# A change to a kernel

A Trainium2 kernel in raw Bass. Each change is traced through the code before it is run; then its result is given, and at the end why.

## The inputs

From the reference program:

~~~python
kernel_name = 'mk_gnn_preln_d2_gnn_r32_00f11a'
~~~

The reference program's inputs, by name, type and shape:

~~~text
x: float32 [3125, 256]
src: int32 [53125]
dst: int32 [53125]
edge_attr_64: float32 [53125, 64]
edge_weight: float32 [53125]
L0_gnn_w1: float32 [64, 256]
L0_gnn_b1: float32 [256]
L0_gnn_w2: float32 [256, 256]
L0_gnn_b2: float32 [256]
L0_gnn_ln_w: float32 [256]
L0_gnn_ln_b: float32 [256]
L0_gnn_wq: float32 [256, 256]
L0_gnn_bq: float32 [256]
L0_gnn_wk: float32 [256, 256]
L0_gnn_bk: float32 [256]
L0_gnn_wv: float32 [256, 256]
L0_gnn_bv: float32 [256]
L0_gnn_wo: float32 [256, 256]
L0_gnn_bo: float32 [256]
L0_gnn_gate: float32 [1]
L1_gnn_W: float32 [256, 256]
L1_gnn_a_l: float32 [1, 4, 64]
L1_gnn_a_r: float32 [1, 4, 64]
~~~

## The kernel

This version passes the check below. Parts that the changes do not touch are left out, as marked.

~~~python
from contextlib import ExitStack
import numpy as np
import concourse.bass as bass
from concourse import mybir
# ... lines 5 to 10 stand in the diff
P = 128
EPS = 1e-5
BIG = 2.0 ** 100
SLOPE = 0.2
TINY = 1e-16
class Step:
    def __init__(self, k, u, unroll, total):
        self.k, self.u, self.unroll, self.total = k, u, unroll, total
    def back(self, d):
        return Step(self.k, self.u - d, self.unroll, self.total)
    @property
    def n(self):
        return self.k * self.unroll + self.u
    def real(self):
        return not isinstance(self.k, int) or 0 <= self.n < self.total
    def first(self, count):
        return isinstance(self.k, int) and self.n < count
    def slot(self, ring):
# ... lines 29 to 45 stand in the diff
    E, RBF = edge_attr_64.shape
    NH0 = 8
    HD0 = H // NH0
    _, NH1, HD1 = a_l.shape
    HE = HD1 + 1
    NT = -(-N // P)
    NLAST = N - (NT - 1) * P
    COLS = 16
    NBLK = -(-E // (P * COLS))
    CC = NBLK * COLS
    REST = E - (NBLK - 1) * P * COLS
    RP, RR = REST // COLS, REST % COLS
    QUADS = CC // 4
    GJ = 2
    GE = GJ * P
    NG = (E + NT * (GE - 1)) // GE
    NG = -(-NG // 4) * 4
    NS = NG * GE
    MINUSED = -(-E // GE)
    REC = H + 4
    KVX = 3 * H
    ROW1 = NH1 * HE + NH1
# ... lines 68 to 70 left out
    kvx_dram = nc.dram_tensor("node_kvx", [N, KVX], F32, kind="Internal").ap()
    row1_dram = nc.dram_tensor("node_row1", [N, ROW1], F32, kind="Internal").ap()
    with ExitStack() as ctx:
        def sb(name, shape, dt=F32):
            return ctx.enter_context(nc.sbuf_tensor(name, shape, dt))
        def sem(name):
            return ctx.enter_context(nc.semaphore(name))
# ... lines 78 to 90 left out
        bqkv = sb("bqkv", [P, KVX])
# ... lines 92 to 97 left out
        gate_bc = sb("gate_bc", [P, 1])
# ... lines 99 to 104 left out
        work = sb("work", [P, NT * CC + NT * CC // 2])
        oh = work[:, NT * CC:].bitcast(BF16).rearrange("p (b c) -> p b c", b=NT)
        rank = work[:, 0:NT * CC].rearrange("p (b c) -> p b c", b=NT)
        acc0 = work[:, 0:NT * H].rearrange("p (t n) -> p t n", t=NT)
        acc1 = work[:, NT * H:NT * (H + NH1 * HE)].rearrange("p (t n) -> p t n", t=NT)
        hl = sb("hl", [P, NT, NH1])
        hrmax = sb("hrmax", [P, NT, NH1])
        mrun = sb("mrun", [P, NT, NH1])
# ... lines 113 to 116 left out
        tot_i = sb("tot_i", [P, NT], I32)
        nch = sb("nch", [P, NT])
        gend = sb("gend", [P, NT])
        off = sb("off", [P, NT])
# ... lines 121 to 127 stand in the diff
        at = [0]
        def carve(n):
            v = arena[:, at[0]:at[0] + n]
# ... lines 131 to 137 stand in the diff
        rbfT = carve(2 * 2 * P).rearrange("p (s c e) -> p s c e", s=2, c=2)
        hidT = carve(2 * 4 * 2 * P).rearrange("p (s m h e) -> p s m h e", s=2, m=2, h=2)
        recA = carve(4 * 4 * REC).rearrange("p (s c n) -> p s c n", s=4, c=4)
        src_i = carve(CC).bitcast(I32)
        dst_i = carve(CC).bitcast(I32)
# ... lines 143 to 148 left out
        recB = carve(8 * GJ * REC).rearrange("p (s c n) -> p s c n", s=8, c=GJ)
        kvx_g = carve(4 * GJ * KVX).rearrange("p (s c n) -> p s c n", s=4, c=GJ)
        prod = carve(GJ * H).rearrange("p (c n) -> p c n", c=GJ)
        msgP = carve(2 * GJ * H).rearrange("p (s c n) -> p s c n", s=2, c=GJ)
        msgA = carve(2 * GJ * H).rearrange("p (s c n) -> p s c n", s=2, c=GJ)
# ... lines 154 to 161 left out
        row1_g = carve(8 * GJ * ROW1).rearrange("p (s c n) -> p s c n", s=8, c=GJ)
        msg1 = carve(2 * GJ * NH1 * HE).rearrange("p (s c n) -> p s c n", s=2, c=GJ)
# ... lines 164 to 174 left out
        sc = sb("sc", [P, 2, GJ, NH0])
        smax = sb("smax", [P, GJ])
        pe_ = sb("pe_", [P, 2, GJ, NH0])
        psum_ = sb("psum_", [P, GJ])
        prec = sb("prec", [P, GJ])
        attn = sb("attn", [P, GJ, NH0])
# ... lines 181 to 187 stand in the diff
        es = sb("es", [P, GJ, NH1])
        em = sb("em", [P, 2, GJ, NH1])
        ew = sb("ew", [P, 2, GJ, NH1])
        ps = ctx.enter_context(nc.psum_tensor("ps", [P, 8, 512], F32))
        tr = (ps[:, 0, 0:2 * P], ps[:, 7, 0:2 * P])
        S = {}
        def s(name):
            if name not in S:
                S[name] = sem(name)
            return S[name]
# ... lines 198 to 203 stand in the diff
        def _(sp):
            def chunks(w):
                return w.rearrange("(c p) n -> p c n", p=P)
# ... lines 207 to 221 left out
            for i, v in enumerate((bk, bv, bq)):
                sp.dma_start(bqkv[:, i * H:(i + 1) * H], row_bc(v, H)).then_inc(s("w_in"), 16)
# ... lines 224 to 231 left out
            with nc.allow_non_contiguous_dma(reason="256 values, once"):
                sp.dma_start(b1_sb[:, :], b1.rearrange("(c p) -> p c", p=P)).then_inc(s("w_in"), 16)
            sp.dma_start(gate_bc[:, :], row_bc(gate, 1)).then_inc(s("w_in"), 16)
            def store_kvx(st):
                i = st.n
# ... lines 237 to 245 stand in the diff
            sp.wait_ge(s("zg_ready"), 1)
            def zero_group(st):
                g = sp.value_load(zg_i[0:1, bass.ds(st.n, 1)], min_val=0, max_val=NG + NT - 1)
# ... lines 249 to 256 stand in the diff
                    sp.wait_ge(s("rbf_used"), 4 * st.n - 4)
                sp.dma_start(rbf[:, st.slot(2), :, :],
                             edge_attr_64[bass.ds(st.n * (P * COLS), P * COLS), :].rearrange(
                                 "(p j) n -> p j n", j=COLS)).then_inc(s(f"rbf_in{st.slot(2)}"), 16)
            run(sp, NBLK - 1, 2, 0, load_rbf)
# ... lines 262 to 269 left out
            for r in range(4):
                sp.wait_ge(s(f"scattered{r}"), 16 * 4 * (QUADS // 4))
            def load_rec(st):
                if not st.first(8):
                    sp.wait_ge(s("rec_used"), st.n - 7)
# ... lines 275 to 278 left out
            def store_row1(st):
                i = st.n
                sp.wait_ge(s("hr_ready"), i + 1)
                rows = NLAST if isinstance(i, int) and i == NT - 1 else P
# ... lines 283 to 285 left out
            def store_out(st):
                i = st.n
                sp.wait_ge(s("out_ready"), i + 1)
                rows = NLAST if isinstance(i, int) and i == NT - 1 else P
                sp.dma_start(out[bass.ds(i * P, rows), :], outb[0:rows, st.slot(2), :]).then_inc(
# ... lines 291 to 295 left out
        def _(pool):
# ... lines 297 to 301 left out
                      allow_small_or_imprecise_dtypes=True).then_inc(s("iota"), 1)
            pool.iota(row_no[:, :], [[0, 1]], base=1, channel_multiplier=1,
                      allow_small_or_imprecise_dtypes=True).then_inc(s("iota"), 1)
# ... lines 305 to 310 stand in the diff
            def residual(st):
                i = st.n
                pool.wait_ge(s("h_ready"), i + 1)
                alone(pool)
                pool.tensor_tensor(xs[:, bass.ds(i, 1), :].rearrange("p a n -> p (a n)"),
                                   xs[:, bass.ds(i, 1), :].rearrange("p a n -> p (a n)"),
                                   hq[:, bass.ds(i, 1), :].rearrange("p a n -> p (a n)"), ALU.add).then_inc(
                                       s("xh"), 1)
                pool.wait_ge(s("xh"), i + 1)
                alone(pool)
                pool.tensor_tensor(xs[:, bass.ds(i, 1), :].rearrange("p a n -> p (a n)"),
                                   xs[:, bass.ds(i, 1), :].rearrange("p a n -> p (a n)"),
                                   bo_bc[:, :], ALU.add).then_inc(s("xhb"), 1)
# ... lines 324 to 345 stand in the diff
                        rec_dram[:, :], bass.IndirectOffsetOnAxis(ap=idxA[:, st.slot(4), c:c + 1], axis=0),
                        recA[:, st.slot(4), c, :], None, bounds_check=NS - 1, oob_is_err=False).then_inc(
                            s(f"scattered{st.slot(4)}"), 16)
            run(pool, QUADS, 4, 2, scatter)
            pool.memset(acc0[:, :, :], 0.0).then_inc(s("acc_zero"), 1)
# ... lines 351 to 358 stand in the diff
                pool.wait_ge(s("idxB_ready"), st.n + 1)
                if not st.first(4):
                    pool.wait_ge(s("rec_used"), st.n - 3)
                    pool.wait_ge(s("msgA_ready"), st.n - 3)
                alone(pool)
                for j in range(GJ):
                    pool.indirect_dma_start(
                        kvx_g[:, st.slot(4), j, :], None, kvx_dram[:, :],
                        bass.IndirectOffsetOnAxis(ap=idxB[:, st.slot(4), j:j + 1], axis=0)).then_inc(
                            s(f"kvx_in{st.slot(4)}"), 16)
            run(pool, NG, 8, 0, gather0)
            pool.wait_ge(s("acc0_done"), NG)
            for r in range(2):
# ... lines 372 to 374 left out
                pool.memset(v.rearrange("p (h d) -> p h d", d=HE)[:, :, HD1:HE], 1.0).then_inc(s("row1_one"), 1)
            def products(st):
# ... lines 377 to 380 left out
                heads = row1[:, r, 0:NH1 * HE].rearrange("p (h d) -> p h d", d=HE)[:, :, 0:HD1]
# ... lines 382 to 407 left out
        def _(act):
# ... lines 409 to 411 left out
            def relu_h(st):
                i = st.n
                act.activation(hq[:, bass.ds(i, 1), :].rearrange("p a n -> p (a n)"),
                               xs[:, bass.ds(i, 1), :].rearrange("p a n -> p (a n)"), ACT.Relu,
                               bias=nmr[:, bass.ds(i, 1)], scale=rstd[:, bass.ds(i, 1)]).then_inc(s("h_ready"), 1)
# ... lines 417 to 425 left out
            run(act, NT, 2, 0, lambda st: copy_xnT(st) if st.real() else None)
            act.wait_ge(s("pos_ready"), 1)
            def mlp(st):
                if st.real():
# ... lines 430 to 435 stand in the diff
                    if not st.first(2):
                        act.wait_ge(s("row_mm"), 2 * st.n - 2)
                    for m in range(2):
# ... lines 439 to 445 stand in the diff
                for j in range(GJ):
                    act.activation(away[:, r, j, :], iota1[:, :], ACT.Abs, bias=srcB[:, st.slot(4), j:j + 1],
                                   scale=-1.0).then_inc(away_ready, 1)
# ... lines 449 to 451 left out
                act.activation(oneh[:, r8, :, :], away[:, r, :, :], ACT.Relu, bias=1.0, scale=-1.0).then_inc(made, 1)
            act.wait_ge(s("acc_zero"), 4)
            def layer0(st):
                e = st.back(4)
                if e.real():
                    act.wait_ge(s("sc_ready"), e.n + 1)
                    if not e.first(2):
                        act.wait_ge(s("attn"), e.n - 1)
                    r = e.slot(2)
                    act.activation(pe_[:, r, :, :], sc[:, r, :, :], ACT.Exp, scale=float(HD0) ** -0.5).then_inc(
                        s("exp0"), 1)
                if st.real():
                    r, r8 = st.slot(4), st.slot(8)
# ... lines 465 to 490 left out
            def node1(st):
# ... lines 492 to 503 left out
                if st.real():
# ... lines 505 to 508 left out
                    act.copy(h2c[:, r, :], ps[:, 1 + r, 0:H]).then_inc(s("h2c"), 1)
            run(act, NT, 2, 1, node1)
            act.wait_ge(s("meta_s"), NG)
            def layer1(st):
                e = st.back(6)
                if e.real():
                    act.wait_ge(s("em"), e.n + 1)
# ... lines 516 to 518 left out
                    act.activation(ew[:, r, :, :], em[:, r, :, :], ACT.Exp).then_inc(s("exp1"), 1)
                e = st.back(4)
                if e.real():
# ... lines 522 to 528 stand in the diff
                    if not st.first(4):
                        old = st.back(4)
                        act.wait_ge(s(f"row1_in{old.slot(8)}"), 32 * old.turn(8) + 32)
                    m = meta_s[:, bass.ds(st.n, 1), :, :].rearrange("p a c n -> p (a c) n")
# ... lines 533 to 536 left out
                if c.real():
                    r = c.slot(2)
                    act.wait_ge(s("oneh_tr1"), c.n + 1)
                    if not c.first(2):
                        act.wait_ge(s("hr_mm"), c.n - 1)
                    act.activation(pen[:, r, :], tr[r], ACT.Copy, bias=-BIG, scale=BIG).then_inc(s("pen"), 1)
                    if not c.first(4):
                        act.wait_ge(s("hm_mm"), c.n - 3)
# ... lines 545 to 548 left out
        def _(dve):
# ... lines 550 to 558 left out
            def tile(t, i):
                return t[:, bass.ds(i, 1), :].rearrange("p a n -> p (a n)")
            def stats(name, source, ready):
# ... lines 562 to 567 left out
                for i in range(NT):
                    ins = dve.bn_aggr(mv[:, i, :], st6[:, i, :])
                link(ins)
            def rstds(n):
                dve.tensor_scalar(rstd[:, :], mv[:, :, 1], EPS, None, ALU.add).then_inc(s(f"var{n}"), 1)
                dve.wait_ge(s(f"std{n}"), 1)
                link(dve.reciprocal(rstd[:, :], rstd[:, :]))
                dve.scalar_tensor_tensor(nmr[:, :], mv[:, :, 0], -1.0, rstd[:, :], ALU.mult, ALU.mult).then_inc(
# ... lines 576 to 582 left out
            rstds(2)
            dve.wait_ge(s("w_in"), 16 * 19)
# ... lines 585 to 604 stand in the diff
            link(dve.tensor_copy(tile_f[:, :], part_i[:, :]))
            link(dve.tensor_single_scalar(part_i[:, :], src_i[:, :], P - 1, ALU.bitwise_and))
            dve.tensor_scalar(meta_in[:, :, 1], part_i[:, :], 1.0, None, ALU.add).then_inc(s("meta_in"), 1)
            dve.tensor_copy(meta_in[:, :, 2], dst_i[:, :]).then_inc(s("meta_in"), 1)
            dve.tensor_copy(meta_in[:, :, 0], cut_in[:, :]).then_inc(s("meta_in"), 1)
            for b in range(NT):
                ins = dve.tensor_scalar(oh[:, b, :], tile_f[:, :], float(b), None, ALU.is_equal)
# ... lines 612 to 627 left out
            link(dve.tensor_tensor(zg_f[:, 0:NT], zg_f[:, 0:NT], spare, ALU.subtract))
            link(dve.tensor_tensor(zg_f[:, 0:NT], zg_f[:, 0:NT], keep, ALU.mult))
            dve.tensor_tensor(zg_i[:, :], zg_f[:, 0:NT], spare, ALU.add).then_inc(s("zg_ready"), 1)
            cmp = rank[:, :, 0:NG]
            for b in range(NT):
# ... lines 633 to 639 stand in the diff
                                             ALU.add, ALU.max)
            link(ins)
            link(dve.tensor_tensor(rank[:, :, :], rank[:, :, :], oh[:, :, :], ALU.mult))
            link(dve.reduce_sum(pos_f[:, :], rank.rearrange("p b c -> p c b"), axis=AX.X))
            link(dve.tensor_scalar(tile_f[:, :], tile_f[:, :], float(NT) - 0.5, SKIP, ALU.is_gt, ALU.mult))
            dve.scalar_tensor_tensor(pos_i[:, :], pos_f[:, :], -1.0, tile_f[:, :], ALU.add, ALU.add).then_inc(
                s("pos_ready"), 1)
            def mlp(st):
# ... lines 648 to 655 left out
                if st.real():
                    r = st.slot(4)
                    if not st.first(4):
                        dve.wait_ge(s(f"scattered{r}"), 64 * st.turn(4))
                    dve.tensor_copy(recA[:, r, :, H:REC], meta_in[:, bass.ds(st.n * 4, 4), :]).then_inc(
                        s("metaA_ready"), 1)
                    for t in range(2):
                        dve.wait_ge(s("row_mm"), 2 * st.n + t + 1)
                        dve.tensor_tensor(recA[:, r, 2 * t:2 * t + 2, 0:H],
                                          ps[:, 5 + t, :].rearrange("p (c n) -> p c n", c=2),
                                          b2_bc[:, :].unsqueeze(1).to_broadcast([P, 2, H]),
                                          ALU.add).then_inc(s("recA_ready"), 1)
            dve.wait_ge(s("meta_in"), 3)
            run(dve, QUADS, 4, 2, mlp)
# ... lines 670 to 731 stand in the diff
                dve.tensor_tensor(tile(xs, i), tile(xs, i), ps[:, 1 + st.slot(2), 0:H], ALU.add).then_inc(s("x1"), 1)
            run(dve, NT, 2, 0, lambda st: node1(st) if st.real() else None)
            stats("x1", xs, s("x1"))
            rstds(3)
            def node2(st):
# ... lines 737 to 747 left out
                dve.reduce_sum(tile(hl, i), hal[:, r, :].rearrange("p (h d) -> p h d", d=HD1), axis=AX.X).then_inc(
                    s("hl_ready"), 1)
                dve.reduce_sum(row1[:, r, NH1 * HE:ROW1], har[:, r, :].rearrange("p (h d) -> p h d", d=HD1),
# ... lines 751 to 828 stand in the diff
            link(dve.reciprocal(den[:, :, :], den[:, :, :]))
            def finish(st):
                i, r = st.n, st.slot(2)
                if not st.first(2):
                    dve.wait_ge(s(f"out_stored{r}"), 16 * st.turn(2))
                ob = outb[:, r, :]
                dve.tensor_tensor(ob.rearrange("p (h d) -> p h d", d=HD1),
                                  tile(acc1, i).rearrange("p (h d) -> p h d", d=HE)[:, :, 0:HD1],
                                  tile(den, i).unsqueeze(2).to_broadcast([P, NH1, HD1]), ALU.mult).then_inc(
                                      s("out_div"), 1)
                dve.wait_ge(s("out_div"), i + 1)
                dve.tensor_tensor(ob, ob, tile(xs, i), ALU.add).then_inc(s("out_ready"), 1)
            run(dve, NT, 2, 0, lambda st: finish(st) if st.real() else None)
        @block.tensor
        def _(pe):
# ... lines 844 to 848 left out
            def node0(st):
                if st.real():
                    i, r = st.n, st.slot(2)
# ... lines 852 to 858 stand in the diff
                    i, r = st.n, st.slot(2)
                    pe.wait_ge(s("xnT"), i + 1)
                    if not st.first(2):
                        pe.wait_ge(s("q_ready"), i - 1)
                    for c in range(2):
                        pe.matmul(ps[:, 1 + r, :], xnT[:, r, c, :], wqkv[:, c, 0:2 * H], start=c == 0, stop=c == 1)
                    for c in range(2):
# ... lines 866 to 872 stand in the diff
            pe.matmul(ps[:, 5, NT:2 * NT], upper[:, :], cnt[:, :], start=True, stop=True).then_inc(s("cnt_mm"), 1)
            pe.wait_ge(s("q_ready"), NT)
            pe.wait_ge(s("pos_ready"), 1)
            def mlp8(k2, u):
                st = Step(k2, u, 8, QUADS)
# ... lines 878 to 889 left out
            def mlp_rest(st):
                st1 = st.back(1)
                if st1.real():
# ... lines 893 to 896 left out
                    for m in range(2):
                        for half in range(2):
                            rows = slice(half * RBF, (half + 1) * RBF)
                            ins = pe.matmul(ps[:, 1 + 2 * r + half, m * 256:m * 256 + 256],
# ... lines 901 to 905 left out
                if st2.real():
                    n, r = st2.n, st2.slot(2)
                    pe.wait_ge(s("hidT"), 2 * n + 2)
                    for t in range(2):
                        if not st2.first(1):
                            pe.wait_ge(s("recA_ready"), 2 * n + t - 1)
                        for half in range(2):
                            for m in range(2):
                                ins = pe.matmul(ps[:, 5 + t, half * H:(half + 1) * H],
# ... lines 915 to 921 left out
            def one_hot_T(st, made, copied, done):
                n, r, r8 = st.n, st.slot(2), st.slot(8)
# ... lines 924 to 927 left out
            def layer0(st):
# ... lines 929 to 932 left out
                if c.real():
                    n, r, r8 = c.n, c.slot(2), c.slot(8)
                    pe.wait_ge(s("rec_used"), n + 1)
                    if not c.first(2):
                        pe.wait_ge(s("acc0_done"), n - 1)
                    for j in range(GJ):
                        pe.matmul(ps[:, 3 + r, 0:H], oneh[:, r8, j, :], msgP[:, r, j, :], start=j == 0, stop=False)
                    pe.wait_ge(s("msgA_ready"), n + 1)
                    for j in range(GJ):
                        ins = pe.matmul(ps[:, 3 + r, 0:H], oneh[:, r8, j, :], msgA[:, r, j, :], start=False,
                                        stop=j == GJ - 1)
                    ins.then_inc(s("agg0_ready"), 1)
# ... lines 945 to 951 stand in the diff
                    for j in range(GJ):
# ... lines 953 to 959 stand in the diff
                    if st.real():
                        i, r = st.n, st.slot(2)
                        if tr_ready is not None:
                            pe.wait_ge(tr_ready, i + 1)
                        if not st.first(2):
                            pe.wait_ge(copied, i - 1)
                        v = src_of(st)
                        transposes(r, v[0], v[1], tr_done)
                    st = st.back(1)
                    if st.real():
                        i, r = st.n, st.slot(2)
                        pe.wait_ge(copied, i + 1)
                        if not st.first(2):
                            pe.wait_ge(bank_free, i - 1)
                        for c in range(2):
                            ins = pe.matmul(ps[:, 1 + r, 0:H], aT[:, r, c, :], w[:, c, :], start=c == 0, stop=c == 1)
                        ins.then_inc(mm_done, 1)
# ... lines 977 to 982 left out
            body = proj(transpose_acc, None, s("aT"), s("a_tr"), wo_sb, s("wo_mm"), s("x1"))
# ... lines 984 to 988 left out
            def layer1(st):
# ... lines 990 to 993 left out
                if c.real():
                    n, r, r4 = c.n, c.slot(2), c.slot(4)
# ... lines 996 to 999 left out
                    for j in range(GJ):
                        ins = pe.matmul(ps[:, 3 + r, j * 8:j * 8 + 8], onehT4[:, r4, j, :],
# ... lines 1002 to 1004 left out
                if d.real():
                    n, r, r8 = d.n, d.slot(2), d.slot(8)
# ... lines 1007 to 1009 left out
                    for j in range(GJ):
                        ins = pe.matmul(ps[:, 5 + r, 0:NH1 * HE], oneh[:, r8, j, :], msg1[:, r, j, :],
# ... lines 1012 to 1014 left out
                if b.real():
                    n, r, r8 = b.n, b.slot(2), b.slot(8)
# ... lines 1017 to 1020 left out
                    for j in range(GJ):
# ... lines 1022 to 1025 left out
                        ins = pe.matmul(bank.rearrange("p (h e) -> p h e", h=NH1), ident_b[:, :],
# ... lines 1027 to 1055 left out
~~~

## The check

Each version is built for the chip and then run in the instruction-level simulator with its race detector on. The run must end, and the outputs must be finite and agree with the reference within bounds. A version can fail by a data race, a semaphore race, a deadlock, NaN or inf, wrong values, a read of memory that it has not written, or a refusal by the build. The simulator fills memory that was never written with NaN and refuses most reads of bytes that still belong to an earlier tile. The race detector takes semaphore waits and drains, with what follows from them, as order. Queue order serves between TensorE's matmuls and transposes, except in the row-tile case below; on another engine it does not order a compute instruction's write after an earlier compute instruction's read, whatever the distance. It also counts as data races, when nothing orders them, two engines on one PSUM bank and 32-partition quadrant, reads included; two matmuls from different row tiles of one tiling mode into one bank and quadrant; and two Pool instructions in which different Q7 cores both read or both write the same 16 partitions, the cores being counted from each operand's start partition. A wait on an engine's compute instruction covers its earlier compute instructions. Most reads of SBUF or PSUM bytes last written under another tensor's name are refused, padding included.

## Change 1, to the kernel above

~~~diff
--- before.py
+++ after.py
@@ -5,6 +5,8 @@
 ALU = mybir.AluOpType
 ACT = mybir.ActivationFunctionType
 AX = mybir.AxisListType
+DVE = mybir.EngineType.DVE
+PE = mybir.EngineType.PE
 F32 = mybir.dt.float32
 BF16 = mybir.dt.bfloat16
 I32 = mybir.dt.int32
@@ -29,17 +31,21 @@
         return self.u % ring
     def turn(self, ring):
         return self.k * (self.unroll // ring) + self.u // ring
-def run(eng, total, unroll, lag, body):
-    head = -(-(lag + max(unroll, 4)) // unroll) * unroll
-    tail = total // unroll * unroll
-    for t in range(min(head, tail)):
-        body(Step(t // unroll, t % unroll, unroll, total))
+def run(eng, total, unroll, lag, body, block=None):
+    head = min(-(-(lag + max(unroll, 4)) // unroll), total // unroll)
+    tail = total // unroll
+    def turn(k, steps):
+        if block is not None:
+            block(k)
+        for u in range(steps):
+            body(Step(k, u, unroll, total))
+    for k in range(head):
+        turn(k, unroll)
     if tail > head:
-        with eng.Fori(head // unroll, tail // unroll) as k:
-            for u in range(unroll):
-                body(Step(k, u, unroll, total))
-    for t in range(max(tail, min(head, tail)), total + lag):
-        body(Step(t // unroll, t % unroll, unroll, total))
+        with eng.Fori(head, tail) as k:
+            turn(k, unroll)
+    for k in range(tail, -(-(total + lag) // unroll)):
+        turn(k, min(unroll, total + lag - k * unroll))
 def gnn_kernel(nc, x, src, dst, edge_attr_64, edge_weight, w1, b1, w2, b2, ln_w, ln_b, wq, bq, wk, bk,
                wv, bv, wo, bo, gate, W, a_l, a_r, out):
     N, H = x.shape
@@ -121,7 +127,7 @@
         zg_f = sb("zg_f", [P, 3 * NT])
         zg_i = sb("zg_i", [P, NT], I32)
         gt_f = sb("gt_f", [P, NG])
-        gt_i = sb("gt_i", [P, NG], I32)
+        gt_i = sb("gt_i", [P, 8 + NG + 8], I32)
         meta_s = sb("meta_s", [P, NG, GJ, 2])
         arena_n = 13056
         arena = sb("arena", [P, arena_n])
@@ -131,7 +137,7 @@
             at[0] += n
             assert at[0] <= arena_n, at[0]
             return v
-        kvx_st = carve(2 * KVX).rearrange("p (s n) -> p s n", s=2)
+        kvx_st = carve(4 * KVX).rearrange("p (s n) -> p s n", s=4)
         xnT = carve(2 * H).rearrange("p (s c e) -> p s c e", s=2, c=2)
         at[0] = 0
         rbf = carve(2 * COLS * RBF).rearrange("p (s c n) -> p s c n", s=2, c=COLS)
@@ -181,7 +187,7 @@
         gmax = sb("gmax", [P, NH1])
         zz = sb("zz", [P, NH1])
         hm = sb("hm", [P, 4, 2 * NH1])
-        mdiff = sb("mdiff", [P, 2, NH1])
+        mdiff = sb("mdiff", [P, 8, NH1])
         mscale = sb("mscale", [P, 8, NH1])
         ez = sb("ez", [P, GJ, NH1])
         el = sb("el", [P, GJ, NH1])
@@ -198,6 +204,11 @@
         block = ctx.enter_context(nc.Block())
         def alone(eng):
             eng.sem_inc(s("waited_" + ("pool" if eng is nc.gpsimd else "dve")), 1)
+        def tiles_of(eng, k, lag):
+            _, values = nc.values_load_multi_w_load_instructions(
+                gt_i[0:1, bass.ds(k * 8 + (8 - lag), 8)], engines=(eng,), min_val=0, max_val=NT - 1,
+                skip_runtime_bounds_check_because="the table's values are bounded by the minimum with NT - 1")
+            return values
         def row_bc(v, n):
             return v.partition_broadcast(P)
         @block.sync
@@ -237,9 +248,9 @@
                 sp.wait_ge(s("xn_ready"), i + 1)
                 sp.wait_ge(s("kv_ready"), i + 1)
                 rows = NLAST if isinstance(i, int) and i == NT - 1 else P
-                sp.dma_start(kvx_dram[bass.ds(i * P, rows), :], kvx_st[0:rows, st.slot(2), :]).then_inc(
-                    s(f"kvx_out{st.slot(2)}"), 16)
-            run(sp, NT, 2, 0, lambda st: store_kvx(st) if st.real() else None)
+                sp.dma_start(kvx_dram[bass.ds(i * P, rows), :], kvx_st[0:rows, st.slot(4), :]).then_inc(
+                    s(f"kvx_out{st.slot(4)}"), 16)
+            run(sp, NT, 4, 0, lambda st: store_kvx(st) if st.real() else None)
             sp.wait_ge(s("const"), 3)
             sp.dma_start(rec_dram[MINUSED * GE:NS, :].rearrange("(g p j) n -> p g (j n)", p=P, j=GJ),
                          zrows[:, :].unsqueeze(1).to_broadcast([P, NG - MINUSED, GJ * REC])).then_inc(s("zeroed"), 16)
@@ -249,8 +260,8 @@
                 sp.dma_start(rec_dram[bass.ds(g * GE, GE), :].rearrange("(p j) n -> p (j n)", j=GJ),
                              zrows[:, :]).then_inc(s("zeroed"), 16)
             run(sp, NT, 1, 0, zero_group)
-            sp.wait_ge(s("kvx_out0"), 16 * (NT - NT // 2))
-            sp.wait_ge(s("kvx_out1"), 16 * (NT // 2))
+            for r in range(4):
+                sp.wait_ge(s(f"kvx_out{r}"), 16 * ((NT - r + 3) // 4))
             sp.wait_ge(s("q_ready"), NT)
             def load_rbf(st):
                 if not st.first(2):
@@ -305,6 +316,7 @@
             pool.iota(iota_g[:, :], [[1, NG]], base=0, channel_multiplier=0,
                       allow_small_or_imprecise_dtypes=True).then_inc(s("iota"), 1)
             pool.memset(ones[:, :], 1.0).then_inc(s("const"), 1)
+            pool.memset(gt_i[:, :], 0).then_inc(s("gt_fill"), 1)
             pool.memset(zrows[:, :], 0.0).then_inc(s("const"), 1)
             pool.memset(meta_in[:, :, :], 0.0).then_inc(s("const"), 1)
             pool.wait_ge(s("w_in"), 16 * 19)
@@ -324,22 +336,21 @@
             run(pool, NT, 1, 0, residual)
             def affine(st):
                 i = st.n
-                xn = kvx_st[:, st.slot(2), 2 * H:3 * H]
+                xn = kvx_st[:, st.slot(4), 2 * H:3 * H]
                 pool.wait_ge(s("xn_norm"), i + 1)
                 alone(pool)
                 pool.tensor_tensor(xn, xn, lnw_bc[:, :], ALU.mult).then_inc(s("xn_w"), 1)
                 pool.wait_ge(s("xn_w"), i + 1)
                 alone(pool)
                 pool.tensor_tensor(xn, xn, lnb_bc[:, :], ALU.add).then_inc(s("xn_ready"), 1)
-            run(pool, NT, 2, 0, lambda st: affine(st) if st.real() else None)
+            run(pool, NT, 4, 0, lambda st: affine(st) if st.real() else None)
             pool.wait_ge(s("zeroed"), 16 * (NT + 1))
             def scatter(st):
                 st = st.back(2)
                 if not st.real():
                     return
                 pool.wait_ge(s("idxA_ready"), st.n + 1)
-                pool.wait_ge(s("metaA_ready"), st.n + 1)
-                pool.wait_ge(s("recA_ready"), 2 * st.n + 2)
+                pool.wait_ge(s("rows_cut"), st.n + 1)
                 alone(pool)
                 for c in range(4):
                     pool.indirect_dma_start(
@@ -351,8 +362,8 @@
             pool.memset(acc1[:, :, :], 0.0).then_inc(s("acc_zero"), 1)
             pool.memset(hrmax[:, :, :], -BIG).then_inc(s("acc_zero"), 1)
             pool.memset(mrun[:, :, :], -BIG).then_inc(s("acc_zero"), 1)
-            pool.wait_ge(s("kvx_out0"), 16 * (NT - NT // 2))
-            pool.wait_ge(s("kvx_out1"), 16 * (NT // 2))
+            for r in range(4):
+                pool.wait_ge(s(f"kvx_out{r}"), 16 * ((NT - r + 3) // 4))
             for r in range(4):
                 pool.wait_ge(s(f"scattered{r}"), 16 * 4 * (QUADS // 4))
             def gather0(st):
@@ -430,6 +441,15 @@
                     if not st.first(4):
                         act.wait_ge(s(f"scattered{st.slot(4)}"), 64 * st.turn(4))
                     act.copy(idxA[:, st.slot(4), :], pos_i[:, bass.ds(st.n * 4, 4)]).then_inc(s("idxA_ready"), 1)
+                c = st.back(2)
+                if c.real():
+                    act.wait_ge(s("metaA_ready"), c.n + 1)
+                    for t in range(2):
+                        act.wait_ge(s("recA_ready"), 2 * c.n + t + 1)
+                        for i in (2 * t, 2 * t + 1):
+                            row = recA[:, c.slot(4), i, :]
+                            ins = act.activation(row[:, 0:H], row[:, 0:H], ACT.Copy, scale=row[:, H:H + 1])
+                    ins.then_inc(s("rows_cut"), 1)
                 st = st.back(1)
                 if st.real():
                     act.wait_ge(s("hid_mm"), st.n + 1)
@@ -439,7 +459,7 @@
                         bank = 1 + 2 * st.slot(2)
                         act.activation(hidT[:, st.slot(2), m, :, :], ps[:, bank:bank + 2, m * 256:m * 256 + 256],
                                        ACT.Silu, bias=b1_sb[:, m:m + 1]).then_inc(s("hidT"), 1)
-            run(act, QUADS, 4, 1, mlp)
+            run(act, QUADS, 4, 2, mlp)
             def one_hot(st, src_ready, away_ready, made, used):
                 n, r, r8 = st.n, st.slot(2), st.slot(8)
                 act.wait_ge(src_ready, n + 1)
@@ -522,7 +542,7 @@
                     act.wait_ge(s("mdiff"), e.n + 1)
                     if not e.first(8):
                         act.wait_ge(s("acc1_scaled"), e.n - 7)
-                    act.activation(mscale[:, e.slot(8), :], mdiff[:, e.slot(2), :], ACT.Exp).then_inc(
+                    act.activation(mscale[:, e.slot(8), :], mdiff[:, e.slot(8), :], ACT.Exp).then_inc(
                         s("mscale"), 1)
                 if st.real():
                     r = st.slot(4)
@@ -585,20 +605,20 @@
             dve.wait_ge(s("xh"), NT)
             def node0(st):
                 if st.real():
-                    i, r = st.n, st.slot(2)
-                    if not st.first(2):
-                        dve.wait_ge(s(f"kvx_out{r}"), 16 * st.turn(2))
+                    i, r = st.n, st.slot(4)
+                    if not st.first(4):
+                        dve.wait_ge(s(f"kvx_out{r}"), 16 * st.turn(4))
                     dve.tensor_scalar(kvx_st[:, r, 2 * H:3 * H], tile(hq, i), rstd[:, bass.ds(i, 1)],
                                       nmr[:, bass.ds(i, 1)], ALU.mult, ALU.add).then_inc(s("xn_norm"), 1)
-                st = st.back(1)
+                st = st.back(3)
                 if st.real():
                     i, r = st.n, st.slot(2)
                     dve.wait_ge(s("qkv_mm"), i + 1)
-                    dve.tensor_tensor(kvx_st[:, r, 0:2 * H], ps[:, 1 + r, :], bqkv[:, 0:2 * H], ALU.add).then_inc(
-                        s("kv_ready"), 1)
+                    dve.tensor_tensor(kvx_st[:, st.slot(4), 0:2 * H], ps[:, 1 + r, :], bqkv[:, 0:2 * H],
+                                      ALU.add).then_inc(s("kv_ready"), 1)
                     dve.tensor_tensor(tile(hq, i), ps[:, 3 + r, 0:H], bqkv[:, 2 * H:3 * H], ALU.add).then_inc(
                         s("q_ready"), 1)
-            run(dve, NT, 2, 1, node0)
+            run(dve, NT, 4, 3, node0)
             dve.wait_ge(s("edges_in"), 16 * 9)
             dve.wait_ge(s("const"), 3)
             link(dve.tensor_single_scalar(part_i[:, :], src_i[:, :], 7, ALU.arith_shift_right))
@@ -633,7 +653,8 @@
                 ins = dve.tensor_scalar(cmp[:, b, :], iota_g[:, :], gend[:, b:b + 1], None, ALU.is_ge)
             link(ins)
             link(dve.reduce_sum(gt_f[:, :], cmp.rearrange("p b g -> p g b"), axis=AX.X))
-            dve.tensor_scalar(gt_i[:, :], gt_f[:, :], float(NT - 1), None, ALU.min).then_inc(s("gt_ready"), 1)
+            dve.wait_ge(s("gt_fill"), 1)
+            dve.tensor_scalar(gt_i[:, 8:8 + NG], gt_f[:, :], float(NT - 1), None, ALU.min).then_inc(s("gt_ready"), 1)
             dve.wait_ge(s("gt_ready"), 1)
             for b in range(NT):
                 ins = dve.tensor_tensor_scan(rank[:, b, :], oh[:, b, :], oh[:, b, :], off[:, b:b + 1],
@@ -670,62 +691,61 @@
             dve.wait_ge(s("acc_zero"), 4)
             def heads(v):
                 return v.rearrange("p c (h d) -> p c h d", d=HD0)
+            tiles = {}
+            def tiles0(k):
+                tiles[7] = tiles_of(DVE, k, 7)
             def layer0(st):
-                a = st.back(3)
-                if a.real():
-                    r, r4, r8, n = a.slot(2), a.slot(4), a.slot(8), a.n
-                    dve.wait_ge(s("qe_ready"), n + 1)
-                    dve.wait_ge(s(f"kvx_in{r4}"), 32 * a.turn(4) + 32)
-                    dve.tensor_tensor(prod[:, :, :], ps[:, 1 + r, :].rearrange("p (c n) -> p c n", c=GJ),
-                                      kvx_g[:, r4, :, 0:H], ALU.mult).then_inc(s("qk"), 1)
-                    dve.wait_ge(s("qk"), n + 1)
-                    if not a.first(2):
-                        dve.wait_ge(s("exp0"), n - 1)
-                    dve.reduce_sum(sc[:, r, :, :], heads(prod), axis=AX.X).then_inc(s("qk_sum"), 1)
-                    dve.wait_ge(s(f"rec_in{r8}"), 16 * a.turn(8) + 16)
-                    dve.wait_ge(s("qk_sum"), n + 1)
-                    dve.tensor_tensor(sc[:, r, :, :], sc[:, r, :, :],
-                                      recB[:, r8, :, H:H + 1].to_broadcast([P, GJ, NH0]), ALU.mult).then_inc(
-                                          s("qk_cut"), 1)
-                    dve.wait_ge(s("qk_cut"), n + 1)
-                    dve.reduce_max(smax[:, :], sc[:, r, :, :], axis=AX.X).then_inc(s("qk_max"), 1)
-                    dve.wait_ge(s("qk_max"), n + 1)
-                    dve.tensor_tensor(sc[:, r, :, :], sc[:, r, :, :],
+                a, b, c = st.back(3), st.back(5), st.back(7)
+                if a.real():
+                    ra, na = a.slot(2), a.n
+                    dve.wait_ge(s("qe_ready"), na + 1)
+                    dve.wait_ge(s(f"kvx_in{a.slot(4)}"), 32 * a.turn(4) + 32)
+                    dve.tensor_tensor(prod[:, :, :], ps[:, 1 + ra, :].rearrange("p (c n) -> p c n", c=GJ),
+                                      kvx_g[:, a.slot(4), :, 0:H], ALU.mult).then_inc(s("qk"), 1)
+                if b.real():
+                    rb, nb = b.slot(2), b.n
+                    xn_b, v_b = kvx_g[:, b.slot(4), :, 2 * H:3 * H], kvx_g[:, b.slot(4), :, H:2 * H]
+                    if not b.first(2):
+                        dve.wait_ge(s("agg0_ready"), nb - 1)
+                    dve.tensor_tensor(msgP[:, rb, :, :], recB[:, b.slot(8), :, 0:H], xn_b, ALU.mult).then_inc(
+                        s("rec_used"), 1)
+                    dve.wait_ge(s("exp0"), nb + 1)
+                    dve.reduce_sum(psum_[:, :], pe_[:, rb, :, :], axis=AX.X).then_inc(s("psum"), 1)
+                if a.real():
+                    dve.wait_ge(s("qk"), na + 1)
+                    dve.reduce_sum(sc[:, ra, :, :], heads(prod), axis=AX.X).then_inc(s("qk_sum"), 1)
+                if b.real():
+                    dve.wait_ge(s("psum"), nb + 1)
+                    dve.reciprocal(prec[:, :], psum_[:, :]).then_inc(s("prec"), 1)
+                if c.real():
+                    acc = tile(acc0, tiles[7][st.u])
+                    dve.wait_ge(s("agg0_ready"), c.n + 1)
+                    dve.tensor_tensor(acc, acc, ps[:, 3 + c.slot(2), 0:H], ALU.add).then_inc(s("acc0_done"), 1)
+                if a.real():
+                    dve.wait_ge(s(f"rec_in{a.slot(8)}"), 16 * a.turn(8) + 16)
+                    dve.wait_ge(s("qk_sum"), na + 1)
+                    dve.tensor_tensor(sc[:, ra, :, :], sc[:, ra, :, :],
+                                      recB[:, a.slot(8), :, H:H + 1].to_broadcast([P, GJ, NH0]),
+                                      ALU.mult).then_inc(s("qk_cut"), 1)
+                if b.real():
+                    dve.wait_ge(s("prec"), nb + 1)
+                    dve.scalar_tensor_tensor(attn[:, :, :], pe_[:, rb, :, :], gate_bc[:, 0:1],
+                                             prec[:, :].unsqueeze(2).to_broadcast([P, GJ, NH0]),
+                                             ALU.mult, ALU.mult).then_inc(s("attn"), 1)
+                if a.real():
+                    dve.wait_ge(s("qk_cut"), na + 1)
+                    dve.reduce_max(smax[:, :], sc[:, ra, :, :], axis=AX.X).then_inc(s("qk_max"), 1)
+                if b.real():
+                    dve.wait_ge(s("attn"), nb + 1)
+                    dve.tensor_tensor(heads(msgA[:, rb, :, :]), heads(v_b),
+                                      attn[:, :, :].unsqueeze(3).to_broadcast([P, GJ, NH0, HD0]),
+                                      ALU.mult).then_inc(s("msgA_ready"), 1)
+                if a.real():
+                    dve.wait_ge(s("qk_max"), na + 1)
+                    dve.tensor_tensor(sc[:, ra, :, :], sc[:, ra, :, :],
                                       smax[:, :].unsqueeze(2).to_broadcast([P, GJ, NH0]), ALU.subtract).then_inc(
                                           s("sc_ready"), 1)
-                b = st.back(5)
-                if b.real():
-                    r, r4, r8, n = b.slot(2), b.slot(4), b.slot(8), b.n
-                    if not b.first(2):
-                        dve.wait_ge(s("agg0_ready"), n - 1)
-                    for j in range(GJ):
-                        ins = dve.scalar_tensor_tensor(msgP[:, r, j, :], recB[:, r8, j, 0:H],
-                                                       recB[:, r8, j, H:H + 1], kvx_g[:, r4, j, 2 * H:3 * H],
-                                                       ALU.mult, ALU.mult)
-                    ins.then_inc(s("rec_used"), 1)
-                    dve.wait_ge(s("exp0"), n + 1)
-                    dve.reduce_sum(psum_[:, :], pe_[:, r, :, :], axis=AX.X).then_inc(s("psum"), 1)
-                    dve.wait_ge(s("psum"), n + 1)
-                    dve.reciprocal(prec[:, :], psum_[:, :]).then_inc(s("prec"), 1)
-                    dve.wait_ge(s("prec"), n + 1)
-                    if not b.first(1):
-                        dve.wait_ge(s("msgA_ready"), n)
-                    dve.scalar_tensor_tensor(attn[:, :, :], pe_[:, r, :, :], gate_bc[:, 0:1],
-                                             prec[:, :].unsqueeze(2).to_broadcast([P, GJ, NH0]),
-                                             ALU.mult, ALU.mult).then_inc(s("attn"), 1)
-                    dve.wait_ge(s("attn"), n + 1)
-                    dve.tensor_tensor(heads(msgA[:, r, :, :]), heads(kvx_g[:, r4, :, H:2 * H]),
-                                      attn[:, :, :].unsqueeze(3).to_broadcast([P, GJ, NH0, HD0]),
-                                      ALU.mult).then_inc(s("msgA_ready"), 1)
-                c = st.back(7)
-                if c.real():
-                    t = dve.value_load(gt_i[0:1, bass.ds(c.n, 1)], min_val=0, max_val=NT - 1)
-                    dve.wait_ge(s("agg0_ready"), c.n + 1)
-                    if not c.first(1):
-                        dve.wait_ge(s("acc0_done"), c.n)
-                    dve.tensor_tensor(tile(acc0, t), tile(acc0, t), ps[:, 3 + c.slot(2), 0:H], ALU.add).then_inc(
-                        s("acc0_done"), 1)
-            run(dve, NG, 8, 7, layer0)
+            run(dve, NG, 8, 7, layer0, tiles0)
             def node1(st):
                 i = st.n
                 dve.wait_ge(s("wo_mm"), i + 1)
@@ -751,78 +771,69 @@
                                axis=AX.X).then_inc(s("hr_ready"), 1)
             run(dve, NT, 2, 0, lambda st: node2(st) if st.real() else None)
             dve.wait_ge(s("hl_ready"), NT)
+            def tiles1(k):
+                tiles[3] = tiles_of(DVE, k, 3)
+                tiles[8] = tiles_of(DVE, k, 8)
             def layer1(st):
-                a = st.back(3)
-                if a.real():
-                    n, r, r4 = a.n, a.slot(2), a.slot(4)
-                    t = dve.value_load(gt_i[0:1, bass.ds(n, 1)], min_val=0, max_val=NT - 1)
-                    dve.wait_ge(s("hr_mm"), n + 1)
-                    if not a.first(1):
-                        dve.wait_ge(s("hrmax"), n)
+                a, b, c, d = st.back(3), st.back(5), st.back(6), st.back(8)
+                if a.real():
+                    na, ta = a.n, tiles[3][st.u]
+                    m_a = hm[:, a.slot(4), NH1:2 * NH1]
+                    dve.wait_ge(s("hr_mm"), na + 1)
                     dve.tensor_reduce(gmax[:, :], ps[:, 1:3, :].rearrange(
                         "p j (h e) -> p h j e", h=NH1), AX.XY, ALU.max).then_inc(s("gmax"), 1)
-                    if not a.first(4):
-                        dve.wait_ge(s("hm_mm"), n - 3)
-                    dve.tensor_copy(hm[:, r4, 0:NH1], tile(hl, t)).then_inc(s("hm_hl"), 1)
-                    dve.wait_ge(s("gmax"), n + 1)
-                    dve.tensor_tensor(tile(hrmax, t), tile(hrmax, t), gmax[:, :], ALU.max).then_inc(s("hrmax"), 1)
-                    dve.wait_ge(s("hrmax"), n + 1)
-                    dve.tensor_tensor(zz[:, :], tile(hrmax, t), tile(hl, t), ALU.add).then_inc(s("zz"), 1)
-                    dve.wait_ge(s("zz"), n + 1)
-                    dve.scalar_tensor_tensor(hm[:, r4, NH1:2 * NH1], zz[:, :], SLOPE, zz[:, :],
-                                             ALU.mult, ALU.max).then_inc(s("hm_ready"), 1)
-                    dve.wait_ge(s("hm_ready"), n + 1)
-                    if not a.first(2):
-                        dve.wait_ge(s("mscale"), n - 1)
-                    if not a.first(1):
-                        dve.wait_ge(s("mrun"), n)
-                    dve.tensor_tensor(mdiff[:, r, :], tile(mrun, t), hm[:, r4, NH1:2 * NH1],
-                                      ALU.subtract).then_inc(s("mdiff"), 1)
-                    dve.wait_ge(s("mdiff"), n + 1)
-                    alone(dve)
-                    dve.tensor_copy(tile(mrun, t), hm[:, r4, NH1:2 * NH1]).then_inc(s("mrun"), 1)
-                d = st.back(8)
+                    dve.tensor_copy(hm[:, a.slot(4), 0:NH1], tile(hl, ta)).then_inc(s("hm_hl"), 1)
+                if b.real():
+                    nb, rb = b.n, b.slot(2)
+                    hme = ps[:, 3 + rb, 0:2 * GJ * NH1].rearrange("p (c n) -> p c n", c=GJ)
+                    dve.wait_ge(s("hm_mm"), nb + 1)
+                    dve.tensor_tensor(ez[:, :, :], hme[:, :, 0:NH1], row1_g[:, b.slot(8), :, NH1 * HE:ROW1],
+                                      ALU.add).then_inc(s("ez"), 1)
+                if a.real():
+                    dve.wait_ge(s("gmax"), na + 1)
+                    dve.tensor_tensor(tile(hrmax, ta), tile(hrmax, ta), gmax[:, :], ALU.max).then_inc(s("hrmax"), 1)
+                if b.real():
+                    dve.wait_ge(s("ez"), nb + 1)
+                    dve.scalar_tensor_tensor(el[:, :, :], ez[:, :, :], SLOPE, ez[:, :, :], ALU.mult,
+                                             ALU.max).then_inc(s("el"), 1)
+                if a.real():
+                    dve.wait_ge(s("hrmax"), na + 1)
+                    dve.tensor_tensor(zz[:, :], tile(hrmax, ta), tile(hl, ta), ALU.add).then_inc(s("zz"), 1)
+                if b.real():
+                    dve.wait_ge(s("el"), nb + 1)
+                    dve.tensor_tensor(es[:, :, :], el[:, :, :], hme[:, :, NH1:2 * NH1], ALU.subtract).then_inc(
+                        s("es"), 1)
+                if a.real():
+                    dve.wait_ge(s("zz"), na + 1)
+                    dve.scalar_tensor_tensor(m_a, zz[:, :], SLOPE, zz[:, :], ALU.mult, ALU.max).then_inc(
+                        s("hm_ready"), 1)
+                if b.real():
+                    dve.wait_ge(s("es"), nb + 1)
+                    dve.tensor_scalar(em[:, rb, :, :], es[:, :, :], 0.0, None, ALU.min).then_inc(s("em"), 1)
                 if d.real():
-                    n, r = d.n, d.slot(2)
-                    t = dve.value_load(gt_i[0:1, bass.ds(n, 1)], min_val=0, max_val=NT - 1)
-                    dve.wait_ge(s("mscale"), n + 1)
-                    if not d.first(1):
-                        dve.wait_ge(s("acc1_done"), n)
-                    at1 = tile(acc1, t)
-                    dve.tensor_tensor(at1.rearrange("p (h d) -> p h d", d=HE), at1.rearrange("p (h d) -> p h d", d=HE),
+                    acc = tile(acc1, tiles[8][st.u])
+                    dve.wait_ge(s("mscale"), d.n + 1)
+                    dve.tensor_tensor(acc.rearrange("p (h d) -> p h d", d=HE), acc.rearrange("p (h d) -> p h d", d=HE),
                                       mscale[:, d.slot(8), :].unsqueeze(2).to_broadcast([P, NH1, HE]),
                                       ALU.mult).then_inc(s("acc1_scaled"), 1)
-                    dve.wait_ge(s("acc1_scaled"), n + 1)
-                    dve.wait_ge(s("agg1_ready"), n + 1)
-                    dve.tensor_tensor(at1, at1, ps[:, 5 + r, 0:NH1 * HE], ALU.add).then_inc(s("acc1_done"), 1)
-                c = st.back(6)
+                if a.real():
+                    dve.wait_ge(s("hm_ready"), na + 1)
+                    dve.tensor_tensor(mdiff[:, a.slot(8), :], tile(mrun, ta), m_a, ALU.subtract).then_inc(
+                        s("mdiff"), 1)
+                    dve.tensor_copy(tile(mrun, ta), m_a).then_inc(s("mrun"), 1)
+                if d.real():
+                    dve.wait_ge(s("agg1_ready"), d.n + 1)
                 if c.real():
-                    n, r, r8 = c.n, c.slot(2), c.slot(8)
-                    dve.wait_ge(s("exp1"), n + 1)
-                    if not c.first(2):
-                        dve.wait_ge(s("agg1_ready"), n - 1)
-                    dve.tensor_tensor(msg1[:, r, :, :].rearrange("p c (h d) -> p c h d", d=HE),
-                                      row1_g[:, r8, :, 0:NH1 * HE].rearrange("p c (h d) -> p c h d", d=HE),
-                                      ew[:, r, :, :].unsqueeze(3).to_broadcast([P, GJ, NH1, HE]),
+                    dve.wait_ge(s("exp1"), c.n + 1)
+                    dve.tensor_tensor(msg1[:, c.slot(2), :, :].rearrange("p c (h d) -> p c h d", d=HE),
+                                      row1_g[:, c.slot(8), :, 0:NH1 * HE].rearrange("p c (h d) -> p c h d", d=HE),
+                                      ew[:, c.slot(2), :, :].unsqueeze(3).to_broadcast([P, GJ, NH1, HE]),
                                       ALU.mult).then_inc(s("msg1_ready"), 1)
-                b = st.back(5)
-                if b.real():
-                    n, r, r8 = b.n, b.slot(2), b.slot(8)
-                    dve.wait_ge(s("hm_mm"), n + 1)
-                    hme = ps[:, 3 + r, 0:2 * GJ * NH1].rearrange("p (c n) -> p c n", c=GJ)
-                    dve.tensor_tensor(ez[:, :, :], hme[:, :, 0:NH1], row1_g[:, r8, :, NH1 * HE:ROW1],
-                                      ALU.add).then_inc(s("ez"), 1)
-                    dve.wait_ge(s("ez"), n + 1)
-                    dve.scalar_tensor_tensor(el[:, :, :], ez[:, :, :], SLOPE, ez[:, :, :], ALU.mult,
-                                             ALU.max).then_inc(s("el"), 1)
-                    dve.wait_ge(s("el"), n + 1)
-                    dve.tensor_tensor(es[:, :, :], el[:, :, :], hme[:, :, NH1:2 * NH1], ALU.subtract).then_inc(
-                        s("es"), 1)
-                    dve.wait_ge(s("es"), n + 1)
-                    if not b.first(2):
-                        dve.wait_ge(s("exp1"), n - 1)
-                    dve.tensor_scalar(em[:, r, :, :], es[:, :, :], 0.0, None, ALU.min).then_inc(s("em"), 1)
-            run(dve, NG, 8, 8, layer1)
+                if d.real():
+                    dve.wait_ge(s("acc1_scaled"), d.n + 1)
+                    dve.tensor_tensor(acc, acc, ps[:, 5 + d.slot(2), 0:NH1 * HE], ALU.add).then_inc(
+                        s("acc1_done"), 1)
+            run(dve, NG, 8, 8, layer1, tiles1)
             dve.wait_ge(s("acc1_done"), NG)
             accv = acc1.rearrange("p t (h d) -> p t h d", d=HE)
             link(dve.tensor_scalar(den[:, :, :], accv[:, :, :, HD1], TINY, None, ALU.add))
@@ -852,7 +863,7 @@
                     pe.wait_ge(s("xn_ready"), i + 1)
                     if not st.first(2):
                         pe.wait_ge(s("xnT"), i - 1)
-                    xn = kvx_st[:, r, 2 * H:3 * H]
+                    xn = kvx_st[:, st.slot(4), 2 * H:3 * H]
                     transposes(r, xn[:, 0:P], xn[:, P:2 * P], s("xn_tr"))
                 st = st.back(1)
                 if st.real():
@@ -866,7 +877,7 @@
                         ins = pe.matmul(ps[:, 3 + r, 0:H], xnT[:, r, c, :], wqkv[:, c, 2 * H:3 * H],
                                         start=c == 0, stop=c == 1)
                     ins.then_inc(s("qkv_mm"), 1)
-            run(pe, NT, 2, 1, node0)
+            run(pe, NT, 4, 1, node0)
             pe.wait_ge(s("cnt_ready"), 1)
             pe.wait_ge(s("const"), 3)
             pe.matmul(ps[:, 5, 0:NT], ones[:, :], cnt[:, :], start=True, stop=True)
@@ -945,7 +956,7 @@
                 b = st.back(2)
                 if b.real():
                     n, r = b.n, b.slot(2)
-                    t = pe.value_load(gt_i[0:1, bass.ds(n, 1)], min_val=0, max_val=NT - 1)
+                    t = q_tiles[0][st.u]
                     pe.wait_ge(s("onehT0"), n + 1)
                     if not b.first(2):
                         pe.wait_ge(s("qk"), n - 1)
@@ -953,7 +964,10 @@
                         ins = pe.matmul(ps[:, 1 + r, j * H:(j + 1) * H], onehT[:, r, j, :],
                                         hq[:, bass.ds(t, 1), :].rearrange("p a n -> p (a n)"), start=True, stop=True)
                     ins.then_inc(s("qe_ready"), 1)
-            run(pe, NG, 8, 7, layer0)
+            q_tiles = {}
+            def tiles0(k):
+                q_tiles[0] = tiles_of(PE, k, 2)
+            run(pe, NG, 8, 7, layer0, tiles0)
             pe.wait_ge(s("acc0_done"), NG)
             def proj(src_of, tr_ready, copied, tr_done, w, mm_done, bank_free):
                 def body(st):
~~~

### Trace

1. Hunks in order.
   - Header: names `DVE` and `PE`.
   - `run` gains `block`, called once per turn.
   - `gt_i` grows to 8+NG+8. `kvx_st` goes to 4 slots and `mdiff` to 8.
   - `tiles_of` loads eight table values per turn.
   - SP stores node rows over `kvx_out0..3`.
   - Pool adds a memset of `gt_i` (`gt_fill`), runs `affine` on 4 slots and waits on `rows_cut` in `scatter`.
   - ACT scales `recA` rows in place (`rows_cut`) and reads `mdiff` by slot 8.
   - DVE `node0` has lag 3, and the `gt_i` write is shifted by 8.
   - DVE `layer0` and `layer1` are interleaved with many waits dropped.
   - PE `node0` and `layer0` follow.

2. Arena growth. `carve(4 * KVX)` with `KVX = 3 * H`. The `row_bc` slices and `xn[:, P:2 * P]` give H=256, so this is 3072 words plus 2·H=512 for `xnT`, below 13056. It fits.

3. `node0` ring. DVE waits on `kvx_out{r}` at `16 * st.turn(4)` before writing `xn` of tile i. For i=4 that is 16, tile 0's store. The k/v add for tile 0 is issued at step 3, before that wait, and needs `qkv_mm` 1, which PE gives after `xn_ready`. The PSUM slot of `st.back(3)` is (u-3)%2, equal to n%2 because the unroll is 4. The final waits `(NT - r + 3) // 4` count the tiles with i%4==r. This closes.

4. Table index. For lag 7, k=0, the start is column 1, and entry u is column 8+(u-7), which is group n. Pad columns are zeros from Pool, and `dve.wait_ge(s("gt_fill"), 1)` orders the DVE write after the memset. The table end: if NG=8q, the last turn is k=q. Lag 2 then spans 8q+6 to 8q+14, inside 8q+16. If NG=8q+4, there is a turn k=q+1 whose lag 2 slice ends at 8q+22, past 8q+20. NG comes from E and NT, which are not worked out here. This stays a possible out-of-bounds slice.

5. `rows_cut`. ACT at step st handles c=st-2 after `metaA_ready` and both `recA_ready` waits. `recA_ready` for group c needs `row_mm`, which needs `hidT` of c, issued by ACT at step c+1. There is no cycle. At st=4, `idxA` waits for scatter 0, which needs `rows_cut` 1 from step 2, already issued. The scale is a [P,1] fp32 column of the same row, outside the written columns 0:H. DVE rewrites the slot only after `scattered{r}`, which follows `rows_cut`. This closes.

6. DVE `layer0`, buffer reuse. Is `sc[:, ra]` rewritten before ACT has read it? Its first write at na follows `dve.wait_ge(s("exp0"), nb + 1)` with nb=na-2, so exp0 ≥ na-1. It is covered. `attn` written at nb against the previous `msgA` read: the `psum` wait in this step concerns an instruction issued after that read, so it covers it. `psum_` and `prec` are covered likewise.

7. `acc0`, the dropped `acc0_done` wait. In a middle step, the add of group n-1 is followed by the waits `qk_cut`, `attn` or `qk_max` on later DVE instructions, which cover it. The tail differs: b is real up to step NG+4 and c up to NG+6. Step NG+5 issues only the add of NG-2, and step NG+6 only `agg0_ready` ≥ NG and the add of NG-1. PE's increment for NG-1 follows `acc0_done` ≥ NG-2 (adds up to NG-3) and `msgA_ready` ≥ NG, issued at step NG+4. Neither covers the add of NG-2. If both groups map to the same tile (trailing groups take NT-1 through the minimum), the second add reads and writes `acc` with nothing after the first. Spare groups make equal tiles likely. The Trainium skill's page on VectorE says the pipeline drain does not make a same-engine read-after-write safe. This is a probable race.

8. DVE `layer1`, `hm` and friends. Writing `hm` slot na%4 needs `hm_mm` ≥ na-3. The previous step's b had nb=na-3 and waited for na-2. It closes. `em` reuse: the previous step's c=nb-2 waited for exp1 ≥ nb-1. It closes. `msg1` reuse follows `agg1_ready` ≥ d.n+1 with d=c-2. It closes. `mdiff` slot 8: ACT's read of na-8 precedes `mscale` na-7, waited for by d=na-5 in this very step. It closes.

9. `mrun`. The new lines are `dve.tensor_tensor(mdiff[:, a.slot(8), :], tile(mrun, ta), m_a, ALU.subtract)` and then at once `dve.tensor_copy(tile(mrun, ta), m_a)`. The old code had `dve.wait_ge(s("mdiff"), n + 1)` and `alone(dve)` between them. Does anything else order them? No instruction stands between, both are DVE and both use the same `ta`. The copy writes `mrun` bytes that the subtract reads. By the check's stated rule, queue order on an engine other than TensorE does not order a write after an earlier read. The wait on `hm_ready` comes before both and covers neither. This meets at na=0 in step 3, whatever the data.

10. `acc1` tail. At steps NG+5 to NG+7 a and b are gone. The add of one step is followed by the next step's scaling after only `mscale`, which ACT derives from earlier `mdiff` values. The pattern of step 7 repeats.

11. Values loads keep two lists of eight registers live on DVE in `layer1`. The register supply is not printed, so a refusal remains a small risk, as does the slice of step 4 for an NG of 8q+4.

12. Weighing. The `mrun` read and following write have no order on any schedule. The `acc0` tail race comes earlier in time and depends on the last two groups sharing a tile. Both are the same kind of failure: unordered SBUF accesses by DVE. The only outcome that could come before is a build refusal over the table slice or registers. The forecast is a data race.

Verdict before the run: it fails with a data race (chance of passing: 5 in 100).

### Result

The version failed with a data race.

~~~text
RaceCondition: Single-core race (core 0)
READ(work) without proper synchronization with prior op WRITE(work) which is DVE instruction #3252, but this READ is only synchronized with DVE instructions through #3251.
Prior Instruction I-4322 : DVE TensorTensor out=[dt.float32@work_set:R[DVE_tmp_4327][[15600, 128], [1, 256]]] in=[dt.float32@work_set:R[DVE_tmp_4327][[15600, 128], [1, 256]], dt.float32@ps_set+1536:[[4096, 128], [1, 256]]] op=AluOpType.add  update:S[acc0_done]++1
Current Instruction I-4330 : DVE TensorTensor out=[dt.float32@work_set:R[DVE_tmp_4335][[15600, 128], [1, 256]]] in=[dt.float32@work_set:R[DVE_tmp_4335][[15600, 128], [1, 256]], dt.float32@ps_set+2048:[[4096, 128], [1, 256]]] op=AluOpType.add  update:S[acc0_done]++1
~~~

## Trying a fix

Step 7 found it: banks 3 (+1536) and 4 (+2048) fit the adds of NG-2 and NG-1, synchronized only through #3251. The repair restores the `acc0_done` wait, and the same-kind waits of step 9 (`mdiff`) and step 10 (`acc1_done`).

~~~diff
--- before.py
+++ after.py
@@ -720,4 +720,6 @@
                 if c.real():
                     acc = tile(acc0, tiles[7][st.u])
+                    if not c.first(1):
+                        dve.wait_ge(s("acc0_done"), c.n)
                     dve.wait_ge(s("agg0_ready"), c.n + 1)
                     dve.tensor_tensor(acc, acc, ps[:, 3 + c.slot(2), 0:H], ALU.add).then_inc(s("acc0_done"), 1)
@@ -814,4 +816,6 @@
                     acc = tile(acc1, tiles[8][st.u])
                     dve.wait_ge(s("mscale"), d.n + 1)
+                    if not d.first(1):
+                        dve.wait_ge(s("acc1_done"), d.n)
                     dve.tensor_tensor(acc.rearrange("p (h d) -> p h d", d=HE), acc.rearrange("p (h d) -> p h d", d=HE),
                                       mscale[:, d.slot(8), :].unsqueeze(2).to_broadcast([P, NH1, HE]),
@@ -821,4 +825,6 @@
                     dve.tensor_tensor(mdiff[:, a.slot(8), :], tile(mrun, ta), m_a, ALU.subtract).then_inc(
                         s("mdiff"), 1)
+                    dve.wait_ge(s("mdiff"), na + 1)
+                    alone(dve)
                     dve.tensor_copy(tile(mrun, ta), m_a).then_inc(s("mrun"), 1)
                 if d.real():
~~~

Each accumulator access now follows the counted completion of the previous add, and the `mrun` copy follows its subtract. All three waits name DVE instructions issued earlier, so they add no cycle, and no space changes. The other dropped waits of `layer1` recount as covered by later instructions' waits. The remaining risk is a fault in `layer1` behind left-out TensorE and ScalarE lines, which the first race kept from running. Chance of passing: 83 in 100.

The patched version passed the check.

The run confirms that the three restored waits close the reported race and whatever followed it at this shape (not run on a chip). It did not test the hunks apart, but the code and the check's rule call for the other two waits as well. Nothing else orders the `mrun` copy after its subtract. In `layer1`, the scaling of NG-1 follows the add of NG-2 with only `mscale` between them, and by the same table both are on one tile. The patch cures the fault; the accumulator waits add nothing new while stage `b` runs, where later waits cover the previous add. The `mrun` copy must again await its subtract; the interleaving stays.

## Why change 1 failed

The deciding rule, from the message and the check, is that Vector queue order does not cover a read after a write. Before the change, each add waited for its predecessor by `dve.wait_ge(s("acc0_done"), c.n)`, in the drain steps too.

The Trainium skill's VectorE page calls a same-engine read-after-write unsafe without a semaphore and gives stale cases of a scalar operand and a tile's tail. This version was not run on a chip, so the harm to these two adds is not known.

The trace in hindsight. Step 7 decided it. Step 10's `acc1` tail and step 9's `mrun` pair have their waits back in the patched version; neither was reported in the failing one (not run past the first race), and no run tested them alone.

The build went through, which settles step 11's register doubt. Step 4's slice doubt hung on an NG not worked out there; the patched version keeps those slices, so they did no harm at this shape. Step 7's "Spare groups make equal tiles likely" was a guess. The reported race shows that NG-2 and NG-1 share a tile, since every earlier add is covered before the next one; it does not show whether they are spare groups.

To carry over. When same-engine waits outside TensorE are dropped because interleaved stages of a software pipeline cover them, check that each conflicting pair, a write after a read included, still has between its accesses a wait that covers the first, or an explicit drain. Do so in the drain steps after the shorter-lag stages end, too.
